# A change to a kernel

A Trainium2 kernel in raw Bass. Each change is traced through the code before it is run; then its result is given, and at the end why.

## The inputs

From the reference program:

~~~python
kernel_name = 'mk_gnn_ffn_d1_gnn_r8_6e23d5'
~~~

The reference program's inputs, by name, type and shape:

~~~text
x: float32 [6250, 256]
src: int32 [100000]
dst: int32 [100000]
edge_attr_256: float32 [100000, 256]
L0_gnn_W1: float32 [512, 256]
L0_gnn_b1: float32 [256]
L0_gnn_W2: float32 [256, 256]
L0_gnn_b2: float32 [256]
L0_gnn_W3: float32 [256, 256]
L0_gnn_b3: float32 [256]
L0_ffn_W_fx: float32 [256, 512]
L0_ffn_b_fx: float32 [512]
L0_ffn_W_x: float32 [256, 512]
L0_ffn_b_x: float32 [512]
L0_ffn_W_slice: float32 [64, 64]
L0_ffn_b_slice: float32 [64]
L0_ffn_W_q: float32 [64, 64]
L0_ffn_W_k: float32 [64, 64]
L0_ffn_W_v: float32 [64, 64]
L0_ffn_W_out: float32 [512, 256]
L0_ffn_b_out: float32 [256]
L0_ffn_temperature: float32 [1, 8, 1, 1]
~~~

## The kernel

This version passes the check below. Parts that the changes do not touch are left out, as marked.

~~~python
from contextlib import ExitStack
import concourse.bass as bass
from concourse import mybir
F32 = mybir.dt.float32
BF16 = mybir.dt.bfloat16
I32 = mybir.dt.int32
U16 = mybir.dt.uint16
ALU = mybir.AluOpType
ACT = mybir.ActivationFunctionType
AX = mybir.AxisListType
P = 128
UNROLL = 4
WINDOW = 32
CHUNK_GROUPS = 4
ROWS_PER_PART = 2
SUBTILES = CHUNK_GROUPS * ROWS_PER_PART
# ... lines 17 to 22 stand in the diff
CREDIT = 16
TWOS = 40
FOURS = 84
LAST_P = 112
# ... lines 27 to 32 stand in the diff
    return not isinstance(t, int) or t < n
def sums_ahead(c, groups):
    if isinstance(c, int):
        return 2 * min(c, TWOS) + CHUNK_GROUPS * max(0, c - TWOS)
    return c * 2 if groups == 2 else c * CHUNK_GROUPS - 2 * TWOS
def run_batches(eng, step):
    def trip(i, groups, parts, what):
        for h in range(2):
            step(i * 2 + h, h, i, groups, parts, what)
    trip(0, 2, P, "x")
    trip(1, 2, P, "x")
    with eng.Fori(2, TWOS // UNROLL) as i:
        trip(i, 2, P, "x")
    with eng.Fori(TWOS // UNROLL, X_TRIPS - 1) as i:
# ... lines 47 to 57 stand in the diff
        step(t, t % UNROLL, t // UNROLL)
    with eng.Fori(peel_front, peel_front + loop_trips) as i:
        for s in range(UNROLL):
            step(i * UNROLL + s, s, i)
    for t in range((peel_front + loop_trips) * UNROLL, total):
        step(t, t % UNROLL, t // UNROLL)
def build(nc, x, dst, edges, w1, b1, w2, b2, w3, b3, w_fx, b_fx, w_x, b_x, w_slice, b_slice,
          w_q, w_k, w_v, w_out, b_out, temperature, out):
    N, F = x.shape
    E = edges.shape[0]
    KF = F // P
    H = temperature.shape[1]
    D, G = w_slice.shape
    S = H * G
    PAIRS = S // P
    TILES = -(-N // P)
    NPAD = TILES * P
    LAST_ROWS = N - (TILES - 1) * P
    CHUNK_EDGES = P * SUBTILES
    LAST_EDGES = LAST_P * SUBTILES
    LAST_GROUP = LAST_P * ROWS_PER_PART
    LOADED = 16 * CHUNK_GROUPS
    E_LAST = FOURS * CHUNK_EDGES
    CHUNKS = FOURS + -(-(E - E_LAST) // LAST_EDGES)
    FULL_CHUNKS = CHUNKS - 1
    E_TAIL = E_LAST + (FULL_CHUNKS - FOURS) * LAST_EDGES
    TAIL_WHOLE = (E - E_TAIL) // LAST_GROUP
    TAIL_GROUPS = TAIL_WHOLE + 1
    TAIL_PARTS = (E - E_TAIL - TAIL_WHOLE * LAST_GROUP) // ROWS_PER_PART
    FEW = CHUNKS - FOURS
    BATCHES = CHUNKS // 2
    X_PAIRS = (-(-N // P) - 1) // 2
# ... lines 90 to 92 left out
    AGG = WIDE * WIDES
# ... lines 94 to 96 left out
    MLP_CHUNKS = (TILES - 1) // 4
# ... lines 98 to 100 left out
    with ExitStack() as ctx:
        def sb(name, shape, dt=F32):
            return ctx.enter_context(nc.sbuf_tensor(name, shape, dt))
        def sem(name):
            return ctx.enter_context(nc.semaphore(name))
        x_sb = sb("x_sb", [P, TILES, F])
        big = sb("big", [P, KF * AGG + KF * NPAD])
        agg = big[:, 0:KF * AGG].rearrange("p (h n) -> p h n", h=KF)
        h1x = big[:, KF * AGG:].rearrange("p (h n) -> p h n", h=KF)
# ... lines 110 to 113 left out
        below = tmp[:, 8000:8000 + SUBTILES * (CHUNKS - TWOS)].rearrange("p (c t) -> p c t", t=SUBTILES)
        steps_of = tmp[:, 8600:8600 + 2 * H1E_TILES].rearrange("p (a i) -> p a i", a=2)
        ring_mem = sb("ring_mem", [P, UNROLL * CHUNK_GROUPS * ROWS_PER_PART * F])
        ring = ring_mem[:, :].rearrange("p (s g k f) -> p s g k f", s=UNROLL, g=CHUNK_GROUPS, k=ROWS_PER_PART)
# ... lines 118 to 125 stand in the diff
        wqkv = part(4352, 384).rearrange("p (w n) -> p w n", w=3)
        bfx_col = part(4736, 4)
# ... lines 128 to 134 stand in the diff
        tok = part(1536, 256)
        k_t = part(1792, 256)
        ones = part(7936, P // 2)
        att_mx = part(8000, 4)
        att_sm = part(8004, 4)
        att_rc = part(8008, 4)
        q_blk = part(5888, 512).rearrange("p (j n) -> p j n", j=PAIRS)
        v_blk = part(6400, 512).rearrange("p (j n) -> p j n", j=PAIRS)
# ... lines 143 to 149 stand in the diff
        wc = side[:, 0:1024].rearrange("p (k n) -> p k n", k=KF)
        w2_sb = side[:, 1024:1536].rearrange("p (k n) -> p k n", k=KF)
        w1b_sb = side[:, 1536:2048].rearrange("p (k n) -> p k n", k=KF)
        c_bc = side[:, 1536:2048]
        m_blk = side[:, 2048:3072].rearrange("p (j n) -> p j n", j=PAIRS)
        halves = side[:, 2048:3072].bitcast(U16).rearrange("p (b h n) -> p b h n", b=2, h=2)
        early = side[:, 0:2048].rearrange("p (b n) -> p b n", b=UNROLL)
        w3_sb = part(2048, 512).rearrange("p (k n) -> p k n", k=KF)
# ... lines 158 to 162 left out
        wx = [part(4096, 512), part(7424, 512)]
        wx_t = part(6400, 1024).rearrange("p (k j n) -> p k j n", k=KF, j=PAIRS)
        bx_rep = side[:, 2048:2560].rearrange("p (j n) -> p j n", j=PAIRS)
        fold_mem = part(7936, 256)
        blk_s = fold_mem[:, 0:128]
# ... lines 168 to 171 left out
        ident = sb("ident", [P, P])
# ... lines 173 to 179 left out
        far_one = sb("far_one", [P, 1])
# ... lines 181 to 183 left out
        b2_sb = sb("b2_sb", [P, KF])
# ... lines 185 to 193 left out
        mv4 = sb("mv4", [P, UNROLL, 2])
        eps = sb("eps", [P, UNROLL])
        mean2 = sb("mean2", [P, TILES])
        rstd2 = sb("rstd2", [P, TILES])
# ... lines 198 to 207 left out
        ps = ctx.enter_context(nc.psum_tensor("ps", [P, 8, 512], F32))
# ... lines 209 to 216 left out
        w2_in = sem("w2_in")
        w3_in = sem("w3_in")
        b3_in = sem("b3_in")
# ... lines 220 to 229 left out
        win_psum = sem("win_psum")
        win_ready = sem("win_ready")
        sums_ready = sem("sums_ready")
        groups_added = sem("groups_added")
# ... lines 234 to 238 left out
        xn1_ready = sem("xn1_ready")
# ... lines 240 to 243 left out
        wx_ready = sem("wx_ready")
# ... lines 245 to 247 left out
        gen_hot = sem("gen_hot")
        gen_sums = sem("gen_sums")
        gen_added = sem("gen_added")
# ... lines 251 to 257 stand in the diff
        h1e_added = sem("h1e_added")
        h1_ready = sem("h1_ready")
        l2_psum = sem("l2_psum")
        h2_ready = sem("h2_ready")
        l3_psum = sem("l3_psum")
        x2_ready = sem("x2_ready")
        bn2_done = sem("bn2_done")
        mv2_ready = sem("mv2_ready")
        mean2_ready = sem("mean2_ready")
        var2_ready = sem("var2_ready")
        rstd2_ready = sem("rstd2_ready")
        fold_v = sem("fold_v")
        fold_t = sem("fold_t")
# ... lines 271 to 300 left out
        def tiles_of(t0, n):
            return x_sb[:, bass.ds(t0, n), :]
        @block.sync
        def _(sp):
            def load_chunk(c, s, groups, parts, done):
                if parts == P:
                    rows = edges[bass.ds(c * CHUNK_EDGES, CHUNK_EDGES), :]
# ... lines 308 to 337 left out
            def batch(b, h, i, groups, parts, what):
                for j in range(2):
                    c, s = b * 2 + j, h * 2 + j
                    if past(c, UNROLL):
                        sp.wait_ge(win_psum, c - (UNROLL - 1))
# ... lines 343 to 345 left out
                        tail_chunk(s, edge_in[s])
                    if isinstance(c, int) and c == 0:
                        rest_of_dst()
# ... lines 349 to 354 stand in the diff
                    sp.dma_start(tiles_of(b * 2, 2),
                                 x[bass.ds(b * (2 * P), 2 * P), :].rearrange("(t p) f -> p t f", p=P)
                                 ).then_inc(x_in, 16)
                if isinstance(b, int) and b == X_PAIRS + 2:
                    sp.dma_start(w1b_sb, w1[F:2 * F, :].rearrange("(k p) n -> p k n", p=P)).then_inc(w1b_in, 16)
                    sp.dma_start(w2_sb, w2.rearrange("(k p) n -> p k n", p=P)).then_inc(w2_in, 16)
            run_batches(sp, batch)
# ... lines 362 to 368 stand in the diff
            sp.dma_start(bsl_bc, b_slice.rearrange("(a g) -> a g", a=1).broadcast_to([P, G])).then_inc(fold_in, 16)
            sp.dma_start(temp_bc, temperature.rearrange("a h b c -> a (h b c)").broadcast_to([P, H])
                         ).then_inc(fold_in, 16)
            sp.wait_ge(blk_clear, 1)
            for hh in range(2):
                sp.dma_start(blk_s[hh * D:(hh + 1) * D, hh * G:(hh + 1) * G], w_slice).then_inc(fold_in, 16)
# ... lines 375 to 431 left out
        def _(pool):
# ... lines 433 to 446 left out
            pool.memset(rel[96:P, FOURS:CHUNKS, :], 0.0).then_inc(rel_clear, 1)
# ... lines 448 to 454 left out
            def rstd(mv, dest, n, ready, tiles_ready, step_sem, done, count):
                pool.wait_ge(ready, tiles_ready)
                pool.tensor_tensor(var_e[:, 0:n], mv, eps[:, 0:n], ALU.add).then_inc(step_sem, 1)
                pool.wait_ge(step_sem, count)
                pool.tensor_tensor(dest, var_e[:, 0:n], half[:, 0:n], ALU.pow).then_inc(done, 1)
            def ln_pair(i, n):
                pool.wait_ge(mv1_ready, i * 2 + n)
                if past(i, 1):
                    pool.wait_ge(xn1_ready, i * 2)
                pool.tensor_tensor(var_e[:, 0:n], mv1[:, 0:n, 1], eps[:, 0:n], ALU.add)
                pool.tensor_tensor(shift1[:, 0:n], mv1[:, 0:n, 0], minus[:, 0:n], ALU.mult).then_inc(var1_ready, 1)
                pool.wait_ge(var1_ready, i + 1)
# ... lines 467 to 503 stand in the diff
            def soft_step(t, s, i):
                if before(t, TILES):
                    pool.wait_ge(max_ready, t + 1)
                    v = soft[:, s, :].rearrange("p (h g) -> p h g", h=H)
# ... lines 508 to 515 stand in the diff
                    pool.tensor_tensor(sw_sum, sw_sum, soft[:, (s - 1) % UNROLL, :], ALU.add).then_inc(sw_summed, 1)
            run_steps(pool, soft_step, TILES + 1, 1, (TILES - 1) // UNROLL - 1)
            pool.wait_ge(xn_used, TILES)
# ... lines 519 to 524 left out
            def residual(t, s, i):
                if past(t, UNROLL):
                    pool.wait_ge(y_ready, t - UNROLL + 1)
                pool.tensor_tensor(xo[:, s, :], x_sb[:, bass.ds(t, 1), :].rearrange("p a f -> p (a f)"),
                                   bout_bc, ALU.add).then_inc(xo_ready, 1)
            run_steps(pool, residual, TILES, 1, MLP_CHUNKS - 1)
        @block.scalar
        def _(act):
            act.dma_start(w1a_sb[:, :, :], w1[0:F, :].rearrange("(k p) n -> p k n", p=P)).then_inc(mlp_in, 16)
            act.dma_start(b1_sb[:, :], b1.rearrange("(m p) -> p m", p=P), allow_slow_non_contiguous=True).then_inc(mlp_in, 16)
            act.dma_start(b2_sb[:, :], b2.rearrange("(m p) -> p m", p=P), allow_slow_non_contiguous=True).then_inc(mlp_in, 16)
            act.wait_ge(agg_clear, 1)
            act.activation(big[:, 0:CLEAR_A], zero[:, 0:1].broadcast_to([P, CLEAR_A]), ACT.Copy).then_inc(agg_clear, 1)
            act.wait_ge(mlp_in, 16 * 3)
            def norm_rows(i, n):
                act.wait_ge(rstd1_ready, i + 1)
                for a in range(n):
                    act.activation(xn[:, a, :], x_sb[:, bass.ds(i * 2 + a, 1), :].rearrange("p a f -> p (a f)"),
                                   ACT.Identity, bias=shift1[:, a:a + 1], scale=rstd1[:, a:a + 1]).then_inc(xn1_ready, 1)
            def copy_ln_t(i, n):
                act.wait_ge(ln_tp, i + 1)
                act.activation(ln_t[:, :, 0:n * P], ps[:, 4, :].rearrange("p (k c) -> p k c", k=KF)[:, :, 0:n * P],
                               ACT.Copy).then_inc(ln_t_ready, 1)
            def copy_h1x(i, n):
                for m in range(KF):
                    act.wait_ge(h1x_psum, i * 2 + (m + 1))
# ... lines 551 to 556 stand in the diff
                act.activation(win_sb[:, h, 0:cols], ps[:, SUM_BANKS[h], 0:cols], ACT.Copy).then_inc(win_ready, 1)
                if what == "x":
                    if past(b, 3):
                        copy_h1x(b - 3, 1 if isinstance(b, int) and b == X_PAIRS + 3 else 2)
                    if past(b, 2) and before(b, X_PAIRS + 3):
                        copy_ln_t(b - 2, 1 if isinstance(b, int) and b == X_PAIRS + 2 else 2)
                    if past(b, 1) and before(b, X_PAIRS + 1):
# ... lines 564 to 603 stand in the diff
                               ACT.Copy).then_inc(xn_t_ready, 1)
            def soft_step(t, s, i):
                if past(t, 2):
# ... lines 607 to 609 left out
                    act.activation(halves[:, s % 2], words(soft[:, (s - 2) % UNROLL, :]), ACT.Copy).then_inc(split_ready, 1)
                if before(t, TILES - 1):
                    if past(t, 1):
                        act.wait_ge(logits_ready, t)
                    copy_xn_t(t + 1, (s + 1) % 2)
# ... lines 615 to 624 stand in the diff
            act.wait_ge(xn_used, TILES)
            act.activation(s_t[:, 1, :], ps[:, 5, :], ACT.Copy).then_inc(att_a, 1)
            act.wait_ge(biased, TILES)
# ... lines 628 to 633 left out
            act.activation(q_blk[0:D, :, 0:G], ps[0:D, 0, 0:PAIRS * G].rearrange("p (j g) -> p j g", j=PAIRS),
                           ACT.Copy, scale=SCALE).then_inc(att_a, 1)
            act.wait_ge(att_p, 3)
            for hh in range(2):
                act.activation(v_blk[hh * D:(hh + 1) * D, :, hh * G:(hh + 1) * G],
                               ps[hh * D:(hh + 1) * D, 7, 0:PAIRS * G].rearrange("p (j g) -> p j g", j=PAIRS),
                               ACT.Copy).then_inc(att_a, 1)
            act.wait_ge(att_v, 11)
            act.activation(att, att, ACT.Exp).then_inc(att_a, 1)
            for b in range(2):
                act.wait_ge(att_t, 5 + b)
                act.activation(vw[:, 2 * b:2 * b + 2, :], ps[:, 4 + b, :].rearrange("p (j f) -> p j f", f=F),
                               ACT.Copy).then_inc(att_a, 1)
# ... lines 647 to 664 left out
        def _(dve):
# ... lines 666 to 670 left out
            def one_hot(c, b):
                where = rel[:, bass.ds(c, 1), :].rearrange("p c t -> p (c t)")
                shape = [P, SUBTILES, WINDOW]
                dve.tensor_tensor(hot[:, b], iota_w[:, :].unsqueeze(1).broadcast_to(shape),
                                  where.unsqueeze(2).broadcast_to(shape), ALU.is_equal).then_inc(hot_ready, 1)
# ... lines 676 to 698 left out
                one_hot(c, c)
            dve.wait_ge(consts, 6)
            dve.tensor_scalar(row_ok[:, :], row_no[:, :], float(LAST_ROWS), None, ALU.is_lt).then_inc(groups_added, CREDIT)
# ... lines 702 to 707 stand in the diff
            dve.wait_ge(dst_in, 16 * 5)
            relative(FOURS - TWOS, base_two, dst_two, rel_two, 0)
            relative(FEW, base_few, dst_few[:, 0:LAST_EDGES], rel_few, 1)
            dve.wait_ge(agg_clear, 3)
            dve.wait_ge(prep_v, bases_one)
            def rest_of_table():
# ... lines 714 to 718 left out
                dve.wait_ge(prep_v, into_bases(FOURS, FEW, CHUNK_GROUPS, 5, 304))
                late = rel[:, TWOS:CHUNKS, :]
                dve.wait_ge(prep_v, then(dve.tensor_scalar(below, late, 0.0, 8192.0, ALU.is_lt, ALU.mult)))
                dve.wait_ge(prep_v, then(dve.tensor_tensor(late, late, below, ALU.add)))
# ... lines 723 to 740 left out
            def add_h1e(i, m, n=4, bank=None):
                at = ps[:, H1E_BANKS[m], 0:n * P] if bank is None else ps[:, bank + m, 0:n * P]
                cols = h1x[:, m, bass.ds(i * 4 * P, n * P)]
                dve.wait_ge(h1e_psum, i * 2 + (m + 1))
                dve.tensor_tensor(cols, cols, at, ALU.add).then_inc(h1e_added, 1)
            def batch(b, h, i, groups, parts, what):
                if isinstance(b, int) and b == 2:
                    rest_of_table()
                if before(b, BATCHES - 2):
                    dve.wait_ge(win_psum, b * 2 + 2)
                    for j in range(2):
                        one_hot(b * 2 + (UNROLL + j), h * 2 + j)
                if what == "h1":
                    if h == 0:
                        dve.wait_ge(h1x_ready, 2 * (X_PAIRS + 1))
                    add_h1e(i - H1E_TRIP, h)
                if h == 0:
                    n_regs = UNROLL * groups
                    dve.load(base_regs[0:n_regs], base_i[0:1, bass.ds(sums_ahead(b * 2, groups), n_regs)])
# ... lines 760 to 763 left out
                for j in range(2):
                    c = b * 2 + j
                    for g in range(groups if before(c, FULL_CHUNKS) else TAIL_GROUPS):
                        dve.wait_ge(groups_added, sums_ahead(c, groups) + (CREDIT + g))
                        win = agg[:, :, bass.ds(base_of[(h * 2 + j) * groups + g], WINDOW)]
                        col, q = (0, j * 2 + g) if groups == 2 else (j * F, g)
                        found = turned_sums[:, col:col + F].rearrange("p (k n) -> p k n", k=KF)
                        dve.tensor_tensor(win, win, found[:, :, q * WINDOW:(q + 1) * WINDOW],
                                          ALU.add).then_inc(groups_added, 1)
# ... lines 773 to 781 left out
                if isinstance(b, int) and b == X_PAIRS:
                    dve.wait_ge(x_tail_in, 16)
                    norm_stats(X_PAIRS, 0)
                    dve.wait_ge(rstd1_ready, X_PAIRS)
                    norm_sums(X_PAIRS, 1)
# ... lines 787 to 792 stand in the diff
                                      ALU.add).then_inc(gen_v, 1)
                dve.wait_ge(gen_h1, 1)
                dve.wait_ge(gen_v, 512 // WINDOW)
                dve.drain().then_inc(gen_group, 1)
                STEPS = 1 + WIDES
                PER_CHUNK = 3 + 2 * STEPS
                def far_chunk(c, steps):
# ... lines 800 to 802 left out
                    dve.tensor_scalar(g_cov, rel[:, bass.ds(c, 1), :].rearrange("p c t -> p (c t)"),
                                      float(WINDOW), float(4 * AGG), ALU.is_lt, ALU.mult).then_inc(gen_v, 1)
                    dve.wait_ge(gen_v, ahead + 2)
                    dve.tensor_tensor(g_abs, g_abs, g_cov, ALU.add).then_inc(gen_v, 1)
                    for half_of, tiles in enumerate(steps):
                        made = half_of * WIDES
                        dve.wait_ge(gen_v, ahead + (3 + half_of * STEPS))
                        dve.tensor_scalar(g_win, g_abs, float(WIDE), None, ALU.add).then_inc(gen_v, 1)
                        with dve.Fori(0, WIDES) as w:
# ... lines 812 to 819 left out
                            dve.tensor_tensor(view, view, ps[:, 0:2, 0:WIDE], ALU.add).then_inc(gen_added, 1)
# ... lines 821 to 824 left out
                far_chunk(FULL_CHUNKS, [range(0, UNROLL), range(UNROLL, UNROLL + ROWS_PER_PART)])
                with dve.Fori(0, H1E_TILES) as i:
                    dve.wait_ge(gen_l1, i + 1)
# ... lines 828 to 853 stand in the diff
            def fold_step(ins):
                ins.then_inc(fold_v, 1)
                folded[0] += 1
                return folded[0]
# ... lines 858 to 881 stand in the diff
                dve.tensor_scalar(xn[:, s, :], x_sb[:, bass.ds(t, 1), :].rearrange("p a f -> p (a f)"),
# ... lines 883 to 890 stand in the diff
                    normalise(t + 1, (s + 1) % UNROLL)
                if before(t, TILES):
# ... lines 893 to 897 left out
                    dve.tensor_tensor(soft[:, s, :], ps[:, s % 2, :], c_bc, ALU.add).then_inc(biased, 1)
                    dve.wait_ge(biased, t + 1)
                    dve.tensor_reduce(mx[:, s, :], heads(soft[:, s, :]), AX.X, ALU.max).then_inc(max_ready, 1)
                if past(t, 1):
                    r = (s - 1) % UNROLL
                    dve.wait_ge(exp_ready, t)
                    dve.tensor_reduce(sm[:, r, :], heads(soft[:, r, :]), AX.X, ALU.add).then_inc(total_ready, 1)
# ... lines 905 to 907 left out
                    out, by = heads(soft[:, r, :]), rc[:, r, :].unsqueeze(2).broadcast_to([P, H, G])
                    if isinstance(t, int) and t == TILES:
# ... lines 910 to 920 stand in the diff
            def att_step(ins):
                ins.then_inc(att_v, 1)
# ... lines 923 to 974 left out
        def _(pe):
            mm = nc.tensor.matmul
            tr = nc.tensor.transpose
# ... lines 978 to 1009 left out
            def window_sums(b, h, i, groups, parts):
# ... lines 1011 to 1015 left out
                if groups == 2:
# ... lines 1017 to 1020 left out
                    last.then_inc(win_psum, 2)
                    return
                for j in range(2):
                    tail = not before(b * 2 + j, FULL_CHUNKS)
                    if j == 1:
                        pe.wait_ge(edge_in[h * 2 + 1], loaded - (16 * (CHUNK_GROUPS - TAIL_GROUPS) if tail else 0))
                    for n in range(per):
                        for g in range(TAIL_GROUPS if tail else groups):
                            rows = TAIL_PARTS if tail and g == TAIL_WHOLE else parts
                            last = one_sum(b, h, j, g, g * per + n, g, j * F, rows, n == 0, n == per - 1)
                    last.then_inc(win_psum, 1)
            def turn(b, h, groups):
                pe.wait_ge(win_ready, b + 1)
                if past(b, 2):
                    pe.wait_ge(groups_added, sums_ahead(b * 2 - 2, groups) + CREDIT)
# ... lines 1036 to 1038 left out
            def first_layer_edges(i, m, n=4, bank=None):
                to = ps[:, H1E_BANKS[m], 0:n * P] if bank is None else ps[:, bank + m, 0:n * P]
                for k in range(KF):
# ... lines 1042 to 1047 stand in the diff
                    pe.wait_ge(prep_v, 22)
                    pe.wait_ge(mlp_in, 16 * 3)
                if what == "x":
# ... lines 1051 to 1054 left out
                else:
                    if h == 0:
                        pe.wait_ge(w1b_in, 16)
                        pe.wait_ge(h1x_ready, 2 * (X_PAIRS + 1))
# ... lines 1059 to 1064 stand in the diff
                if isinstance(b, int) and b == 2:
                    far_row()
                if isinstance(b, int) and b == 3:
                    pe.wait_ge(prep_v, 27)
                    far_reg.append(pe.value_load(far_i[0:1, 0:1], min_val=0, max_val=1))
            def ln_transposes(i, n):
                pe.wait_ge(xn1_ready, i * 2 + n)
# ... lines 1072 to 1086 left out
            def far_chunk(c, steps, parts, loads):
                for half_of, tiles in enumerate(steps):
                    with pe.Fori(0, WIDES) as w:
# ... lines 1090 to 1092 left out
                        for h in range(KF):
                            for t in tiles:
                                rows = parts[half_of]
# ... lines 1096 to 1100 left out
            with pe.If(far_reg[0] > 0):
# ... lines 1102 to 1107 left out
                pe.wait_ge(gen_group, CHUNKS + 1)
                with pe.Fori(0, H1E_TILES) as i:
                    pe.wait_ge(gen_h1, i + 1)
# ... lines 1111 to 1183 stand in the diff
                    last = tr(ps[:, 2 + s % 2, k * P:(k + 1) * P], xn[:, s, k * P:(k + 1) * P], ident[:, :])
                last.then_inc(tp_ready, 1)
            def soft_step(t, s, i):
# ... lines 1187 to 1199 left out
                if before(t, TILES):
# ... lines 1201 to 1203 left out
                    for k in range(KF):
                        last = mm(ps[:, s % 2, :], lhsT=xn_t[:, s % 2, k, :], rhs=wc[:, k, :],
                                  start=(k == 0), stop=(k == KF - 1))
# ... lines 1207 to 1217 stand in the diff
            pe.wait_ge(att_clear, 1)
            pe.wait_ge(sw_summed, TILES + 1)
            by_head = sw_sum.rearrange("p (j h g) -> p h j g", j=PAIRS, h=2)
# ... lines 1221 to 1224 left out
            for k in range(KF):
# ... lines 1226 to 1229 left out
                for j in range(PAIRS):
                    for hh in range(2):
                        cols = slice((2 * j + hh) * G, (2 * j + hh + 1) * G)
# ... lines 1233 to 1236 left out
            for n, bank in enumerate((0, 3, 7)):
                mm(ps[:, bank, 0:PAIRS * G], lhsT=wqkv[:, n, :], rhs=tok, start=True, stop=True).then_inc(att_p, 1)
# ... lines 1239 to 1259 left out
            def project(t, s, i):
# ... lines 1261 to 1263 left out
                for j in range(PAIRS):
# ... lines 1265 to 1268 left out
                    rows = (stage if past(t, UNROLL) else early)[:, s, j * P:(j + 1) * P]
# ... lines 1270 to 1287 left out
~~~

## The check

Each version is built for the chip and then run in the instruction-level simulator with its race detector on. The run must end, and the outputs must be finite and agree with the reference within bounds. A version can fail by a data race, a semaphore race, a deadlock, NaN or inf, wrong values, a read of memory that it has not written, or a refusal by the build. The simulator fills memory that was never written with NaN and refuses most reads of bytes that still belong to an earlier tile.

## Change 1, to the kernel above

~~~diff
--- before.py
+++ after.py
@@ -17,6 +17,7 @@
 SUM_BANKS = (0, 1)
 TURN_BANKS = (2, 3)
 H1E_BANKS = (6, 7)
+L3_BANKS = (4, 6)
 M_BANKS = (4, 6, 5, 7)
 EPS_LN = 1e-5
 EPS_NORM = 1e-5
@@ -27,6 +28,8 @@
 X_TRIPS = 13
 H1E_TRIP = 14
 H1E_TILES = 11
+H2_TILES = H1E_TILES - 1
+H2_CREDIT = 2
 def past(t, n):
     return not isinstance(t, int) or t >= n
 def before(t, n):
@@ -47,11 +50,12 @@
         trip(i, 4, P, "x")
     trip(X_TRIPS - 1, 4, P, "x")
     trip(X_TRIPS, 4, P, "x")
-    with eng.Fori(H1E_TRIP, FOURS // UNROLL) as i:
-        trip(i, 4, P, "h1")
+    trip(H1E_TRIP, 4, P, "h1")
+    with eng.Fori(H1E_TRIP + 1, FOURS // UNROLL) as i:
+        trip(i, 4, P, "h2")
     with eng.Fori(FOURS // UNROLL, H1E_TRIP + H1E_TILES - 1) as i:
-        trip(i, 4, LAST_P, "h1")
-    trip(H1E_TRIP + H1E_TILES - 1, 4, LAST_P, "h1")
+        trip(i, 4, LAST_P, "h2")
+    trip(H1E_TRIP + H1E_TILES - 1, 4, LAST_P, "h2")
 def run_steps(eng, step, total, peel_front, loop_trips):
     first = peel_front * UNROLL
     for t in range(first):
@@ -118,8 +122,7 @@
         ring8 = ring_mem[:, :].rearrange("p (s t f) -> p s t f", s=UNROLL, t=SUBTILES)
         def part(start, size):
             return ring_mem[:, start:start + size]
-        h1_t = part(0, 1024).rearrange("p (m n) -> p m n", m=KF)
-        h2_t = part(1024, 1024).rearrange("p (m n) -> p m n", m=KF)
+        hid = agg
         wfx_sb = part(2048, 1024).rearrange("p (k n) -> p k n", k=KF)
         wout_sb = part(3072, 1024).rearrange("p (j n) -> p j n", j=PAIRS)
         bout_bc = part(4096, 256)
@@ -128,7 +131,7 @@
         sw_sum = part(4864, 512)
         soft = part(5376, 2048).rearrange("p (b n) -> p b n", b=UNROLL)
         xn_t = part(7424, 512).rearrange("p (b k n) -> p b k n", b=2, k=KF)
-        b3_bc = sw_sum[:, 0:F]
+        b3_bc = sb("b3_bc", [P, F])[:, :]
         s_t = part(0, 1024).rearrange("p (k n) -> p k n", k=KF)
         den = part(1024, 256)
         raw = part(1280, 256)
@@ -143,7 +146,7 @@
         att = part(6912, 256)
         a_blk = part(7424, 512).rearrange("p (j n) -> p j n", j=PAIRS)
         stage = soft
-        o_sb = h1_t.rearrange("p m n -> p (m n)").rearrange("p (b f) -> p b f", b=UNROLL)
+        o_sb = part(0, 1024).rearrange("p (b f) -> p b f", b=UNROLL)
         side = sb("side", [P, 3072])
         hot = side[:, 0:UNROLL * SUBTILES * WINDOW].rearrange("p (b t n) -> p b t n", b=UNROLL, t=SUBTILES)
         win_sb = side[:, 2048:3072].rearrange("p (b n) -> p b n", b=2)
@@ -251,7 +254,9 @@
         gen_group = sem("gen_group")
         gen_l1 = sem("gen_l1")
         gen_h1 = sem("gen_h1")
-        far_done = sem("far_done")
+        gen_relu = sem("gen_relu")
+        gen_l2 = sem("gen_l2")
+        gen_h2 = sem("gen_h2")
         wx_in = sem("wx_in")
         xb3_ready = sem("xb3_ready")
         h1e_psum = sem("h1e_psum")
@@ -349,6 +354,7 @@
                 if isinstance(b, int) and b == 1:
                     sp.wait_ge(x_clear, 1)
                     sp.dma_start(x_sb[0:LAST_ROWS, TILES - 1, :], x[(TILES - 1) * P:N, :]).then_inc(x_tail_in, 16)
+                    sp.dma_start(b3_bc, b3.rearrange("(a n) -> a n", a=1).broadcast_to([P, F])).then_inc(b3_in, 16)
                 if what == "x" and before(b, X_PAIRS):
                     if past(b, 1):
                         sp.wait_ge(x_in, b * 16)
@@ -362,7 +368,6 @@
             sp.wait_ge(win_psum, CHUNKS - 2)
             sp.dma_start(w3_sb, w3.rearrange("(k p) n -> p k n", p=P)).then_inc(w3_in, 16)
             sp.wait_ge(win_psum, CHUNKS)
-            sp.dma_start(b3_bc, b3.rearrange("(a n) -> a n", a=1).broadcast_to([P, F])).then_inc(b3_in, 16)
             for k in range(KF):
                 sp.dma_start(wx[k], w_x[k * P:(k + 1) * P, :]).then_inc(wx_in, 16)
             sp.dma_start(bx_col, b_x.rearrange("(j p) -> p j", p=P), allow_slow_non_contiguous=True).then_inc(fold_in, 16)
@@ -467,37 +472,32 @@
                 pool.tensor_tensor(rstd1[:, 0:n], var_e[:, 0:n], half[:, 0:n], ALU.pow).then_inc(pow1_ready, 1)
                 pool.wait_ge(pow1_ready, i + 1)
                 pool.tensor_tensor(shift1[:, 0:n], shift1[:, 0:n], rstd1[:, 0:n], ALU.mult).then_inc(rstd1_ready, 1)
+            def add_b3(i, n):
+                pool.wait_ge(xn1_ready, i * 2 + n)
+                pool.tensor_tensor(tiles_of(i * 2, n), tiles_of(i * 2, n),
+                                   b3_bc.unsqueeze(1).broadcast_to([P, n, F]), ALU.add).then_inc(xb3_ready, 1)
             ln_pair(0, 2)
+            pool.wait_ge(b3_in, 16)
             with pool.Fori(1, X_PAIRS) as i:
                 ln_pair(i, 2)
+                add_b3(i - 1, 2)
             ln_pair(X_PAIRS, 1)
+            add_b3(X_PAIRS - 1, 2)
+            add_b3(X_PAIRS, 1)
             pool.wait_ge(win_psum, CHUNKS)
             pool.memset(blk_s, 0.0).then_inc(blk_clear, 1)
-            pool.wait_ge(xn1_ready, TILES)
-            pool.wait_ge(b3_in, 16)
-            def add_b3(i, n):
-                pool.tensor_tensor(tiles_of(i * 4, n), tiles_of(i * 4, n),
-                                   b3_bc.unsqueeze(1).broadcast_to([P, n, F]), ALU.add).then_inc(xb3_ready, 1)
-            def rstd_chunk(i, n):
-                rstd(mv4[:, 0:n, 1], rstd2[:, bass.ds(i * 4, n)], n, mv2_ready, i * 4 + n, var2_ready,
-                     rstd2_ready, i + 1)
-            add_b3(0, 4)
-            add_b3(1, 4)
-            rstd_chunk(0, 4)
-            with pool.Fori(1, 3) as i:
-                add_b3(i + 1, 4)
-                pool.wait_ge(rstd2_ready, i)
-                rstd_chunk(i, 4)
+            def rstd_chunk(step, i, n, seen):
+                if past(step, 1):
+                    pool.wait_ge(rstd2_ready, step)
+                rstd(mv4[:, 0:n, 1], rstd2[:, bass.ds(i * 4, n)], n, mv2_ready, seen, var2_ready, rstd2_ready, step + 1)
+            for i in range(3):
+                rstd_chunk(i, i, 4, i * 4 + 4)
             pool.wait_ge(fold_t, 1)
             pool.memset(wqkv, 0.0).then_inc(late_clear, 1)
-            with pool.Fori(3, MLP_CHUNKS - 1) as i:
-                add_b3(i + 1, 4)
-                pool.wait_ge(rstd2_ready, i)
-                rstd_chunk(i, 4)
-            add_b3(MLP_CHUNKS, 1)
-            pool.wait_ge(rstd2_ready, MLP_CHUNKS - 1)
-            rstd_chunk(MLP_CHUNKS - 1, 4)
-            pool.wait_ge(xb3_ready, MLP_CHUNKS + 1)
+            with pool.Fori(3, MLP_CHUNKS - 2) as i:
+                rstd_chunk(i, i, 4, i * 4 + 4)
+            rstd_chunk(MLP_CHUNKS - 2, MLP_CHUNKS, 1, TILES - 8)
+            rstd_chunk(MLP_CHUNKS - 1, MLP_CHUNKS - 2, 4, TILES - 4)
             pool.memset(sw_sum, 0.0).then_inc(sw_summed, 1)
             pool.wait_ge(fold_v, 7)
             pool.memset(ones, 1.0).then_inc(att_clear, 1)
@@ -508,8 +508,7 @@
                     pool.tensor_tensor(v, v, mx[:, s, :].unsqueeze(2).broadcast_to([P, H, G]),
                                        ALU.subtract).then_inc(shifted, 1)
                 if isinstance(t, int) and t == 0:
-                    pool.wait_ge(rstd2_ready, MLP_CHUNKS)
-                    rstd_chunk(MLP_CHUNKS, 1)
+                    rstd_chunk(MLP_CHUNKS, MLP_CHUNKS - 1, 4, TILES)
                 if past(t, 1) and before(t, TILES + 1):
                     pool.wait_ge(sw_ready, t)
                     pool.wait_ge(sw_summed, t)
@@ -551,6 +550,15 @@
                     act.activation(h1x[:, m, bass.ds(i * 2 * P, n * P)], ps[:, 5 + m, 0:n * P],
                                    ACT.Identity, bias=b1_sb[:, m:m + 1]).then_inc(h1x_ready, 1)
             far_reg = []
+            def relu_one(i, cols):
+                act.wait_ge(h1e_added, i * 2 + 3)
+                act.activation(hid[:, :, bass.ds(i * 4 * P, cols)], h1x[:, :, bass.ds(i * 4 * P, cols)],
+                               ACT.Relu).then_inc(h1_ready, 1)
+            def relu_two(i, cols, halves):
+                act.wait_ge(l2_psum, i + 1)
+                for m in range(KF):
+                    act.activation(hid[:, m, bass.ds(i * 4 * P, cols)], halves[m], ACT.Relu,
+                                   bias=b2_sb[:, m:m + 1]).then_inc(h2_ready, 1)
             def evacuate(b, h, i, groups, parts, what):
                 cols = groups // 2 * F
                 act.wait_ge(win_psum, b * 2 + 2)
@@ -564,40 +572,33 @@
                         norm_rows(b - 1, 2)
                     if isinstance(b, int) and b == X_PAIRS + 1:
                         norm_rows(X_PAIRS, 1)
+                elif h == 1:
+                    relu_one(i - H1E_TRIP, 4 * P)
+                    if what == "h2":
+                        relu_two(i - (H1E_TRIP + 1), 4 * P, [ps[:, 4 + m, :] for m in range(KF)])
                 if isinstance(b, int) and b == X_PAIRS + 3:
                     far_reg.append(act.value_load(far_i[0:1, 0:1], min_val=0, max_val=1))
             run_batches(act, evacuate)
-            def relu_one(i, cols):
-                act.wait_ge(h1e_added, i * 2 + 3)
-                if past(i, 1):
-                    act.wait_ge(l2_psum, i)
-                act.activation(h1_t[:, :, 0:cols], h1x[:, :, bass.ds(i * 4 * P, cols)], ACT.Relu).then_inc(h1_ready, 1)
-            def relu_two(i, cols, halves):
-                act.wait_ge(l2_psum, i + 1)
-                if past(i, 1):
-                    act.wait_ge(l3_psum, i)
-                for m in range(KF):
-                    act.activation(h2_t[:, m, 0:cols], halves[m], ACT.Relu,
-                                   bias=b2_sb[:, m:m + 1]).then_inc(h2_ready, 1)
-            def l2_banks(parity):
-                return [ps[:, 2 * parity + m, :] for m in range(KF)]
-            act.wait_ge(win_psum, CHUNKS - 2)
             with act.If(far_reg[0] > 0):
-                act.wait_ge(far_done, 1)
-            relu_one(0, 4 * P)
-            for i in range(3):
-                relu_one(i + 1, 4 * P)
-                relu_two(i, 4 * P, l2_banks(i % 2))
-                if i == 1:
-                    act.wait_ge(fold_t, 1)
-                    for k in range(KF):
-                        act.activation(wx_t[:, k].rearrange("p j n -> p (j n)"), ps[:, 6 + k, :], ACT.Copy
-                                       ).then_inc(wx_ready, 1)
-            with act.Fori(0, (MLP_CHUNKS - 4) // 2) as j:
-                for a in (1, 0):
-                    i = j * 2 + (4 - a)
-                    relu_one(i + 1, 4 * P)
-                    relu_two(i, 4 * P, l2_banks(a))
+                with act.Fori(0, H1E_TILES) as i:
+                    act.wait_ge(gen_h1, i + 2)
+                    act.activation(hid[:, :, bass.ds(i * 4 * P, 4 * P)], h1x[:, :, bass.ds(i * 4 * P, 4 * P)],
+                                   ACT.Relu).then_inc(gen_relu, 1)
+                act.wait_ge(gen_relu, H1E_TILES)
+                act.drain().then_inc(gen_h2, 1)
+                with act.Fori(0, H2_TILES) as i:
+                    act.wait_ge(gen_l2, i + 1)
+                    act.activation(hid[:, 0, bass.ds(i * 4 * P, 4 * P)], ps[:, 4, :], ACT.Relu, bias=b2_sb[:, 0:1])
+                    act.activation(hid[:, 1, bass.ds(i * 4 * P, 4 * P)], ps[:, 5, :], ACT.Relu,
+                                   bias=b2_sb[:, 1:2]).then_inc(gen_h2, 1)
+            relu_two(MLP_CHUNKS - 2, 4 * P, [ps[:, m, :] for m in range(KF)])
+            relu_one(MLP_CHUNKS - 1, 4 * P)
+            relu_one(MLP_CHUNKS, P)
+            act.wait_ge(fold_t, 1)
+            for k in range(KF):
+                act.activation(wx_t[:, k].rearrange("p j n -> p (j n)"), ps[:, 2 + k, :], ACT.Copy).then_inc(wx_ready, 1)
+            relu_two(MLP_CHUNKS - 1, 4 * P, [ps[:, m, :] for m in range(KF)])
+            relu_two(MLP_CHUNKS, P, [ps[:, 0, m * P:(m + 1) * P] for m in range(KF)])
             def copy_xn_t(t, b):
                 act.wait_ge(tp_ready, t + 1)
                 act.activation(xn_t[:, b], ps[:, 2 + b, 0:2 * P].rearrange("p (k n) -> p k n", k=KF),
@@ -615,10 +616,7 @@
                 if before(t, TILES):
                     act.wait_ge(shifted, t + 1)
                     act.activation(soft[:, s, :], soft[:, s, :], ACT.Exp).then_inc(exp_ready, 1)
-            relu_one(MLP_CHUNKS, P)
-            relu_two(MLP_CHUNKS - 1, 4 * P, l2_banks((MLP_CHUNKS - 1) % 2))
             copy_xn_t(0, 0)
-            relu_two(MLP_CHUNKS, P, [ps[:, 1, m * P:(m + 1) * P] for m in range(KF)])
             run_steps(act, soft_step, TILES + 2, 2, (TILES - 1) // UNROLL - 2)
             def merge_early(t):
                 act.activation(words(early[:, t, :]), sw_t[:, t], ACT.Copy).then_inc(staged, 1)
@@ -702,6 +700,7 @@
             bases_one = into_bases(0, TWOS, 2, 7, 0)
             dve.wait_ge(lowest_ready, 2)
             dve.tensor_scalar(steps_of, steps_of, 0.0, float(UNROLL * P), ALU.is_le, ALU.mult).then_inc(lowest_ready, 1)
+            dve.memset(far_one[:, :], 0.0).then_inc(h2_ready, H2_CREDIT)
             dve.wait_ge(lowest_ready, 3)
             dve.tensor_reduce(lowest[:, :], steps_of, AX.X, ALU.add).then_inc(h1e_added, 1)
             dve.wait_ge(h1e_added, 1)
@@ -787,6 +786,8 @@
             run_batches(dve, batch)
             with dve.If(far_reg[0] > 0):
                 dve.wait_ge(groups_added, CREDIT + ALL_SUMS)
+                dve.wait_ge(h1_ready, H1E_TILES)
+                dve.wait_ge(h2_ready, 2 * H2_TILES + H2_CREDIT)
                 dve.memset(agg[:, :, 0:H1E_NODES], 0.0).then_inc(gen_h1, 1)
                 for n in range(512 // WINDOW):
                     dve.tensor_scalar(g_iota[:, n * WINDOW:(n + 1) * WINDOW], iota_w[:, :], float(n * WINDOW), None,
@@ -828,26 +829,26 @@
                     cols = h1x[:, :, bass.ds(i * 4 * P, 4 * P)]
                     dve.tensor_tensor(cols, cols, ps[:, 6:8, :], ALU.add).then_inc(gen_h1, 1)
                 dve.wait_ge(gen_h1, H1E_TILES + 1)
-                dve.drain().then_inc(far_done, 1)
-            def residual(i, n):
-                if past(i, 1):
-                    dve.wait_ge(var2_ready, i)
-                dve.wait_ge(xb3_ready, i + 1)
-                dve.wait_ge(l3_psum, i + 1)
+            def residual(step, i, n, bank, seen):
+                if past(step, 1):
+                    dve.wait_ge(var2_ready, step)
+                dve.wait_ge(l3_psum, step + 1)
                 rows = tiles_of(i * 4, n)
-                dve.tensor_tensor(rows, rows, ps[:, 4:6, :].rearrange("p b (t f) -> p (b t) f", f=F)[:, 0:n, :],
-                                  ALU.add).then_inc(x2_ready, 1)
+                found = ps[:, bank:bank + (n + 1) // 2, :].rearrange("p b (t f) -> p (b t) f", f=F)[:, 0:n, :]
+                dve.tensor_tensor(rows, rows, found, ALU.add).then_inc(x2_ready, 1)
                 dve.wait_ge(consts, 6)
-                dve.wait_ge(x2_ready, i + 1)
+                dve.wait_ge(x2_ready, step + 1)
                 for a in range(n):
                     dve.bn_stats(bn6[:, a, :], x_sb[:, bass.ds(i * 4 + a, 1), :].rearrange("p a f -> p (a f)")
                                  ).then_inc(bn2_done, 1)
-                dve.wait_ge(bn2_done, i * 4 + n)
+                dve.wait_ge(bn2_done, seen)
                 dve.tensor_copy(carrier[:, :], bn6[:, 0, 0:1])
                 for a in range(n):
                     dve.bn_aggr(mv4[:, a, :], bn6[:, a, :]).then_inc(mv2_ready, 1)
-                dve.wait_ge(mv2_ready, i * 4 + n)
+                dve.wait_ge(mv2_ready, seen)
                 dve.tensor_copy(mean2[:, bass.ds(i * 4, n)], mv4[:, 0:n, 0]).then_inc(mean2_ready, 1)
+            def full_residual(i, parity):
+                residual(i, i, 4, L3_BANKS[parity], i * 4 + 4)
             def heads(v):
                 return v.rearrange("p (h g) -> p h g", h=H)
             folded = [0]
@@ -858,24 +859,27 @@
             for m in range(KF):
                 add_h1e(MLP_CHUNKS - 1, m)
             for m in range(KF):
-                add_h1e(MLP_CHUNKS, m, n=1, bank=4)
+                add_h1e(MLP_CHUNKS, m, n=1, bank=2)
             dve.wait_ge(fold_in, 16 * 5)
             dve.wait_ge(fold_v, fold_step(dve.tensor_scalar(inv_temp, temp_bc, 0.1, 5.0, ALU.max, ALU.min)))
             fold_step(dve.reciprocal(inv_temp, inv_temp))
             fold_step(dve.tensor_copy(bx_rep, bx_col.unsqueeze(2).broadcast_to([P, PAIRS, P])))
             inv_all = inv_temp.unsqueeze(2).broadcast_to([P, H, G])
-            residual(0, 4)
-            residual(1, 4)
+            dve.wait_ge(xb3_ready, X_PAIRS + 1)
+            for i in range(4):
+                full_residual(i, i % 2)
             dve.wait_ge(fold_t, 2)
             for k in range(KF):
-                fold_step(dve.tensor_tensor(heads(wc[:, k, :]), heads(ps[:, 6 + k, :]), inv_all, ALU.mult))
-            residual(2, 4)
+                fold_step(dve.tensor_tensor(heads(wc[:, k, :]), heads(ps[:, 2 + k, :]), inv_all, ALU.mult))
+            full_residual(4, 0)
+            full_residual(5, 1)
             dve.wait_ge(fold_t, 3)
-            dve.wait_ge(fold_v, fold_step(dve.tensor_tensor(heads(c_bc), heads(ps[:, 6, :]),
+            dve.wait_ge(fold_v, fold_step(dve.tensor_tensor(heads(c_bc), heads(ps[:, 2, :]),
                                                             bsl_bc.unsqueeze(1).broadcast_to([P, H, G]), ALU.add)))
             fold_step(dve.tensor_tensor(heads(c_bc), heads(c_bc), inv_all, ALU.mult))
-            with dve.Fori(3, MLP_CHUNKS - 1) as i:
-                residual(i, 4)
+            with dve.Fori(3, MLP_CHUNKS // 2 - 1) as j:
+                for a in range(2):
+                    full_residual(j * 2 + a, a)
             def normalise(t, s):
                 if past(t, UNROLL):
                     dve.wait_ge(xn_used, t - UNROLL + 1)
@@ -883,8 +887,6 @@
                                   mean2[:, bass.ds(t, 1)], rstd2[:, bass.ds(t, 1)], ALU.subtract, ALU.mult
                                   ).then_inc(xn2_ready, 1)
             def soft_step(t, s, i):
-                if isinstance(t, int) and t == 1:
-                    residual(MLP_CHUNKS, 1)
                 if isinstance(t, int) and t == 3:
                     dve.wait_ge(rstd2_ready, MLP_CHUNKS + 1)
                 if past(t, 1) and before(t, TILES - 1):
@@ -910,11 +912,12 @@
                         dve.scalar_tensor_tensor(out, out, row_ok[:, 0:1], by, ALU.mult, ALU.mult).then_inc(sw_ready, 1)
                     else:
                         dve.tensor_tensor(out, out, by, ALU.mult).then_inc(sw_ready, 1)
-            dve.wait_ge(rstd2_ready, MLP_CHUNKS - 1)
-            dve.wait_ge(fold_t, 3)
+            dve.wait_ge(rstd2_ready, MLP_CHUNKS - 3)
             normalise(0, 0)
             normalise(1, 1)
-            residual(MLP_CHUNKS - 1, 4)
+            residual(MLP_CHUNKS - 2, MLP_CHUNKS, 1, 3, TILES - 8)
+            residual(MLP_CHUNKS - 1, MLP_CHUNKS - 2, 4, L3_BANKS[0], TILES - 4)
+            residual(MLP_CHUNKS, MLP_CHUNKS - 1, 4, L3_BANKS[1], TILES)
             dve.wait_ge(fold_v, 7)
             run_steps(dve, soft_step, TILES + 1, 1, (TILES - 1) // UNROLL - 1)
             n_att = [0]
@@ -1042,6 +1045,11 @@
                     last = mm(to, lhsT=w1b_sb[:, k, m * P:(m + 1) * P], rhs=agg[:, k, bass.ds(i * 4 * P, n * P)],
                               start=(k == 0), stop=(k == KF - 1))
                 return last
+            def second_layer(i, m, to, cols):
+                for k in range(KF):
+                    last = mm(to, lhsT=w2_sb[:, k, m * P:(m + 1) * P], rhs=hid[:, k, bass.ds(i * 4 * P, cols)],
+                              start=(k == 0), stop=(k == KF - 1))
+                return last
             def batch(b, h, i, groups, parts, what):
                 window_sums(b, h, i, groups, parts)
                 if isinstance(b, int) and b == 2:
@@ -1059,6 +1067,14 @@
                         pe.wait_ge(groups_added, sums_ahead(b * 2, groups) + CREDIT)
                     pe.wait_ge(h1e_added, (i - H1E_TRIP) * 2 + 1)
                     first_layer_edges(i - H1E_TRIP, h).then_inc(h1e_psum, 1)
+                    if what == "h2":
+                        if h == 0:
+                            pe.wait_ge(w2_in, 16)
+                            pe.wait_ge(h1_ready, i - H1E_TRIP)
+                        pe.wait_ge(h2_ready, (i - H1E_TRIP) * 2 + (H2_CREDIT - 3 + h))
+                        last = second_layer(i - (H1E_TRIP + 1), h, ps[:, 4 + h, :], 4 * P)
+                        if h == KF - 1:
+                            last.then_inc(l2_psum, 1)
                 turn(b, h, groups)
                 if isinstance(b, int) and b == 1:
                     rest_of_table()
@@ -1111,73 +1127,76 @@
                     for m in range(KF):
                         last = first_layer_edges(i, m)
                     last.then_inc(gen_l1, 1)
+                pe.wait_ge(gen_relu, H1E_TILES)
+                with pe.Fori(0, H2_TILES) as i:
+                    pe.wait_ge(gen_h2, i + 1)
+                    for m in range(KF):
+                        last = second_layer(i, m, ps[:, 4 + m, :], 4 * P)
+                    last.then_inc(gen_l2, 1)
+                pe.wait_ge(gen_h2, H2_TILES + 1)
             def layer2(i, cols, halves):
                 pe.wait_ge(h1_ready, i + 1)
-                if past(i, 2):
-                    pe.wait_ge(h2_ready, i * 2 - 2)
                 for m in range(KF):
-                    for k in range(KF):
-                        last = mm(halves[m], lhsT=w2_sb[:, k, m * P:(m + 1) * P],
-                                  rhs=h1_t[:, k, 0:cols], start=(k == 0), stop=(k == KF - 1))
+                    last = second_layer(i, m, halves[m], cols)
                 last.then_inc(l2_psum, 1)
-            def layer3(i, n):
-                pe.wait_ge(h2_ready, i * 2 + 2)
-                if past(i, 1):
-                    pe.wait_ge(x2_ready, i)
+            def layer3(step, i, n, bank):
+                if past(step, 2):
+                    pe.wait_ge(x2_ready, step - 1)
                 for a in range(n):
                     for k in range(KF):
-                        last = mm(ps[:, 4 + a // 2, (a % 2) * F:(a % 2 + 1) * F],
-                                  lhsT=h2_t[:, k, a * P:(a + 1) * P], rhs=w3_sb[:, k, :],
+                        last = mm(ps[:, bank + a // 2, (a % 2) * F:(a % 2 + 1) * F],
+                                  lhsT=hid[:, k, (i * 4 + a) * P:(i * 4 + a + 1) * P], rhs=w3_sb[:, k, :],
                                   start=(k == 0), stop=(k == KF - 1))
                 last.then_inc(l3_psum, 1)
-            def l2_banks(parity):
-                return [ps[:, 2 * parity + m, :] for m in range(KF)]
+            def full_layer3(i, parity):
+                layer3(i, i, 4, L3_BANKS[parity])
             def fold_transposes():
                 pe.wait_ge(wx_in, 16 * KF)
-                pe.wait_ge(h1e_added, 2 * MLP_CHUNKS + 1)
+                pe.wait_ge(h1e_added, 2 * (MLP_CHUNKS + 1) + 1)
                 for k in range(KF):
                     for j in range(PAIRS):
-                        last = tr(ps[:, 6 + k, j * P:(j + 1) * P], wx[k][:, j * P:(j + 1) * P], ident[:, :])
+                        last = tr(ps[:, 2 + k, j * P:(j + 1) * P], wx[k][:, j * P:(j + 1) * P], ident[:, :])
                 last.then_inc(fold_t, 1)
             def fold_weights():
                 pe.wait_ge(wx_ready, KF)
                 pe.wait_ge(fold_in, 16 * 5)
                 for j in range(PAIRS):
                     for k in range(KF):
-                        last = mm(ps[:, 6 + k, j * P:(j + 1) * P], lhsT=wx_t[:, k, j, :], rhs=blk_s, start=True, stop=True)
+                        last = mm(ps[:, 2 + k, j * P:(j + 1) * P], lhsT=wx_t[:, k, j, :], rhs=blk_s, start=True, stop=True)
                 last.then_inc(fold_t, 1)
             def fold_biases():
                 pe.wait_ge(fold_v, 5)
                 for j in range(PAIRS):
-                    last = mm(ps[:, 6, j * P:(j + 1) * P], lhsT=bx_rep[:, j, :], rhs=blk_s, start=True, stop=True)
+                    last = mm(ps[:, 2, j * P:(j + 1) * P], lhsT=bx_rep[:, j, :], rhs=blk_s, start=True, stop=True)
                 last.then_inc(fold_t, 1)
-            pe.wait_ge(w2_in, 16)
-            pe.wait_ge(groups_added, sums_ahead(CHUNKS - 2, CHUNK_GROUPS) + CREDIT)
-            layer2(0, 4 * P, l2_banks(0))
+            layer2(MLP_CHUNKS - 2, 4 * P, [ps[:, m, :] for m in range(KF)])
             pe.wait_ge(groups_added, CREDIT + ALL_SUMS)
             pe.wait_ge(h1e_added, 2 * H1E_TILES + 1)
             for m in range(KF):
                 first_layer_edges(MLP_CHUNKS - 1, m).then_inc(h1e_psum, 1)
             for m in range(KF):
-                first_layer_edges(MLP_CHUNKS, m, n=1, bank=4).then_inc(h1e_psum, 1)
-            layer2(1, 4 * P, l2_banks(1))
+                first_layer_edges(MLP_CHUNKS, m, n=1, bank=2).then_inc(h1e_psum, 1)
             pe.wait_ge(w3_in, 16)
-            pe.wait_ge(h1e_added, 2 * (MLP_CHUNKS + 1) + 1)
-            layer3(0, 4)
+            pe.wait_ge(h2_ready, 2 * H2_TILES + H2_CREDIT)
+            full_layer3(0, 0)
+            pe.wait_ge(h1e_added, 2 * MLP_CHUNKS + 1)
+            full_layer3(1, 1)
             fold_transposes()
-            layer2(2, 4 * P, l2_banks(0))
-            layer3(1, 4)
+            pe.wait_ge(h2_ready, 2 * (H2_TILES + 1) + H2_CREDIT)
+            layer2(MLP_CHUNKS - 1, 4 * P, [ps[:, m, :] for m in range(KF)])
+            full_layer3(2, 0)
+            full_layer3(3, 1)
             fold_weights()
-            layer2(3, 4 * P, l2_banks(1))
-            layer3(2, 4)
+            pe.wait_ge(h2_ready, 2 * (H2_TILES + 2) + H2_CREDIT)
+            layer2(MLP_CHUNKS, P, [ps[:, 0, m * P:(m + 1) * P] for m in range(KF)])
+            full_layer3(4, 0)
+            full_layer3(5, 1)
             fold_biases()
-            with pe.Fori(0, (MLP_CHUNKS - 4) // 2) as j:
-                for a in (0, 1):
-                    i = j * 2 + (4 + a)
-                    layer2(i, 4 * P, l2_banks(a))
-                    layer3(i - 1, 4)
-            layer2(MLP_CHUNKS, P, [ps[:, 1, m * P:(m + 1) * P] for m in range(KF)])
-            layer3(MLP_CHUNKS - 1, 4)
+            for i in range(6, MLP_CHUNKS - 2):
+                full_layer3(i, i % 2)
+            pe.wait_ge(h2_ready, 2 * (MLP_CHUNKS + 1) + H2_CREDIT)
+            layer3(MLP_CHUNKS - 2, MLP_CHUNKS, 1, 3)
+            layer3(MLP_CHUNKS - 1, MLP_CHUNKS - 2, 4, L3_BANKS[0])
             def tp_rows(t, s):
                 pe.wait_ge(xn2_ready, t + 1)
                 for k in range(KF):
@@ -1207,11 +1226,10 @@
                     last.then_inc(logits_ready, 1)
                 if isinstance(t, int) and t == TILES - 1:
                     token_sums(1)
-                if isinstance(t, int) and t == 0:
-                    layer3(MLP_CHUNKS, 1)
                 if before(t, TILES - 1):
                     tp_rows(t + 1, (s + 1) % UNROLL)
             tp_rows(0, 0)
+            layer3(MLP_CHUNKS, MLP_CHUNKS - 1, 4, L3_BANKS[1])
             pe.wait_ge(fold_v, 7)
             run_steps(pe, soft_step, TILES + 3, 2, (TILES - 1) // UNROLL - 2)
             pe.wait_ge(late_in, 16 * 10)
~~~

### Trace

1. Hunks in diff order.
 - Constants: `L3_BANKS`, `H2_TILES` = 10, `H2_CREDIT` = 2.
 - `run_batches`: trip 14 is peeled with "h1"; trips 15 to 24 now carry `what` = "h2".
 - Buffers: `h1_t` and `h2_t` go, `hid = agg`; `b3_bc` gets its own [P, F] buffer; `o_sb` is respelled on the same bytes.
 - Semaphores: `far_done` goes; `gen_relu`, `gen_l2`, `gen_h2` come.
 - SP: the `b3_bc` load moves to batch 1.
 - Pool: `add_b3` works in pairs beside `ln_pair`; `rstd_chunk` is reordered by step.
 - ACT: `relu_one` and `relu_two` run inside `evacuate`; there is a new far branch and a new tail.
 - DVE: a credit memset on `far_one`, two waits before the agg memset, `residual` by step and bank, and folds read bank 2 and up.
 - PE: `second_layer` in `batch` (banks 4, 5), far loops, and a reordered tail with layer 3 in banks 4/5 and 6/7.

2. Constants. `trip(X_TRIPS)` issues batches 26 and 27, and the last x batch is X_PAIRS + 3, so X_PAIRS = 24, TILES = 49 and MLP_CHUNKS = 12. The last trip is 14 + 11 - 1 = 24, so batches run 0 to 49 and CHUNKS = 100. FOURS // UNROLL = 21, so the loops cover trips 15 to 20, 21 to 23, and the peeled 24.

3. Does moving the b3 add early disturb layer norm 1? `add_b3(i, n)` waits `xn1_ready` at i*2+n, which `norm_rows` raises after its read of each tile. Statistics of the pair come earlier still, since `rstd1_ready` gates `norm_rows`. `pool.wait_ge(b3_in, 16)` stands before the first add, and the load now targets its own bytes. For the last pair, `add_b3(24, 1)` waits 49 = TILES. The added space is 1 KiB per partition, less than a total could be formed for here.

4. Credit on `h2_ready`. The memset of `far_one` raises it to 2. PE at trip i, half h waits (i-14)*2 + (h-1). At trip 15 these are 1 and 2, met by the credit alone. At trip 16 they are 3 and 4, that is, `relu_two(0)` for m = 0 and m = 1, which frees banks 4 and 5. ACT increments only after `l2_psum`, which PE raises after passing its credit waits, so no two sources compete for the trip 15 waits. Other writers of `far_one` stand in left-out lines.

5. Banks 4 and 5 before trip 15. The x phase used bank 4 for `ln_t` and banks 5, 6 for h1x. PE waits `h1x_ready` at 2*25 = 50, the full count of `copy_h1x` (25 pair steps cover 49 tiles, two increments each). ACT issues `copy_ln_t` for a pair before its `copy_h1x`, and its queue is FIFO with the later copy's data depending on PE's use of `ln_t`. Banks are free.

6. In-place `hid`. `relu_two(t)` overwrites `hid` tile t once `l2_psum` reaches t+1. That is raised by the last matmul of m = 1, and matmuls complete in program order, so both m have read the tile. `relu_one(t)` waits `h1e_added` at 2t+3, after DVE consumed both edge sums, so PE has read agg tile t. Later windows into that tile depend on the base checks, whose lines are partly left out.

7. Who raises `h1e_added`? The reduce into `lowest` gives 1. Every further increment comes from `add_h1e`, `.then_inc(h1e_added, 1)`. The call for tiles 0 to 10 stands in the DVE `batch`:
   `if what == "h1":` / `if h == 0: dve.wait_ge(h1x_ready, ...)` / `add_h1e(i - H1E_TRIP, h)`.
 The question is whether this test was widened to cover "h2". The DVE hunks start at lines 702, 787, 828, 858, 883 and 910; none reaches this test, which lies between the printed `def add_h1e` and the `dve.load`. The line stays as printed. PE's counterpart is an `else:` after `if what == "x":`, and ACT's is `elif h == 1:`, so both accept "h2".

8. Could a left-out piece supply the calls? Lines 760 to 763 and 773 to 781 of that function are unseen. They belong to the passing version, in which "h2" never occurs, and there the printed call already makes both additions per trip. A second call in them would have doubled the count. Nothing there can recognise the new label.

9. Run by hand.
 - Trip 14 ("h1"): PE issues edge sums of tile 0 and `h1e_psum` = 2. DVE makes two adds, `h1e_added` = 3. ACT runs `relu_one(0)` (waits 3), `h1_ready` = 1.
 - Trip 15, batch 30: PE waits `h1e_added` >= 3, passes, writes bank 6; layer 2 of tile 0 goes into bank 4. DVE skips `add_h1e`. ACT only evacuates, since h = 0.
 - Batch 31: PE waits 3 again, writes bank 7 (`h1e_psum` = 4), layer 2 half 1, `l2_psum` = 1, then `turn` with `win_ready` >= 32, which ACT has raised. ACT now enters `relu_one(1)` and waits `h1e_added` >= 5. The value is 3.
 - Trip 16, batch 32: PE passes its window sums, then waits `h1e_added` >= (16-14)*2+1 = 5. It stops before `turn`.
 - DVE finishes batch 31 and reaches batch 32, whose adds read `turned_sums` from the turn PE never issues.

10. Can anything release this? DVE's next `add_h1e` is `add_h1e(MLP_CHUNKS - 1, m)` after `run_batches`, beyond all batches. DVE needs PE's turns to get there, PE needs `h1e_added` 5, and ACT needs the same value. SP waits on `win_psum` and Pool later on `win_psum` at CHUNKS; neither touches `h1e_added`. The cycle is closed on every schedule.

11. Remaining places, briefly. In the tail, PE waits `h2_ready` at 22 before layer 3 of tile 0, which matches credit 2 plus 2*10. The bank-2 fold waits `h1e_added` at 27 = 1 + 2*13, consistent only if all adds ran. The far branch's waits on `h1_ready` 11 are equally downstream. None of these is reached.

12. Weighing. The early b3 add, the credit and the in-place `hid` close on their printed waits, and no race turned up in trips 14 and 15. The certain fault is the DVE label test: ten trips lose their additions, `h1e_added` sticks at 3, and ACT at batch 31 and PE at batch 32 wait for 5. The forecast is a hang near trip 16.

Verdict before the run: it deadlocks (chance of passing: 3 in 100).

### Result

The version deadlocked.

~~~text
DeadlockException: Deadlock detected!
simulate(): machine quiescent with 8 timeline(s) still parked — deadlock:
  Core 0: DVE waits for PE, PE waits for DVE.
  The program has branches, so an instruction said to be still to come may never run.
  Core 0: DVE is stuck at I-2985 (RegisterAlu, just before kernel.py:770): sums_ready (Sem126) is 32 and must be >= 33. PE I-5013 (Matmult, kernel.py:1040) adds 1 on each pass of its loop, and PE is stuck in that loop at I-6337; 5 more instructions would add to it.
  Core 0: PE is stuck at I-6337 (FusedRegOps, just before kernel.py:1045): h1e_added (Sem154) is 3 and must be >= 5. DVE I-3740 (TensorTensor, kernel.py:744) would add 1, but comes 262 instructions after I-2985, where DVE is stuck; 3 more instructions would add to it.
  Core 0: ACT is stuck at I-6058 (FusedRegOps, just before kernel.py:555): h1e_added (Sem154) is 3 and must be >= 5. DVE I-3740 (TensorTensor, kernel.py:744) would add 1, but comes 262 instructions after I-2985, where DVE is stuck; 3 more instructions would add to it.
  Core 0: PL is stuck at I-815 (Memset, kernel.py:488): win_psum (Sem124) is 66 and must be >= 100. PE I-4937 (Matmult, kernel.py:1011) adds 1 on each pass of its loop, and PE is stuck in that loop at I-6337; 11 more instructions would add to it.
  Core 0: SP is stuck at I-5981 (FusedRegOps, just before kernel.py:313): win_psum (Sem124) is 66 and must be >= 67. PE I-4937 (Matmult, kernel.py:1011) adds 1 on each pa
~~~

## Trying a fix

Step 7 of the trace found this. PE and ACT are both stuck with `h1e_added` at 3 where 5 is needed, and DVE waits for `sums_ready` 33. Trips labelled "h2" skip `add_h1e` behind `if what == "h1":`. The test must admit both labels; PE's `else:` and ACT's `elif` already do.

~~~diff
--- before.py
+++ after.py
@@ -750,5 +750,5 @@
                     for j in range(2):
                         one_hot(b * 2 + (UNROLL + j), h * 2 + j)
-                if what == "h1":
+                if what != "x":
                     if h == 0:
                         dve.wait_ge(h1x_ready, 2 * (X_PAIRS + 1))
~~~

Trips 14 to 24 then make two additions each, so `h1e_added` reaches 1 + 22 = 23 after the batches and 27 after the two tail tiles, as PE and ACT wait. The new risk lies in what never ran: ReLU in place over `agg` while later windows are still added, the far branch and the reordered tail. Their printed counts close (`h2_ready` 22, 24, 26, 28; `TILES - 8` = 41), but the window bases rest partly on left-out lines, so a pass is likely rather than certain. Chance of passing: 82 in 100.

The patched version passed the check.

The run confirms that the deadlock is gone and that no fault shows behind it in the simulator; the patched version was not run on a chip. The patch cures the fault: the skipped additions into `h1x` are made again in trips 15 to 24, with no order added beyond the `add_h1e` path that trip 14 already took. It gives up no part of the change. No other printed label test needs mending. Before that run, the text listed ReLU over `agg` beside later window additions as never having run. That is true only in part: `relu_one(0)` ran in trip 14, and DVE added the windows of batches 30 and 31 after it; `relu_two` and the later tiles had not run. The lines that set `far_i`, which `far_reg` loads, are left out and no message shows its value, so the pass does not show that the far branch was taken.

## Why change 1 failed

The deciding rule comes from the code: a wait cannot end if the only remaining increments lie behind it. After trip 14 the next reachable `add_h1e` calls were those after `run_batches`, which DVE could not reach without PE's turns.

Before the change the equality test was safe, since every trip from 14 on was labelled "h1". A chip would hang too, since engines synchronise only through semaphores, as the Trainium skill's architecture page states. Not run on a chip.

The trace in hindsight. The forecast was right. Step 7 decided it by setting DVE's label test against those of PE and ACT, and steps 9 and 10 gave the order in which the engines stop. Step 8 argued about left-out lines, and the one-line repair bears out that they supply no additions for the new label. Steps 4 and 6 left the other writers of `far_one` and the window base checks to unseen lines. The passing run of the patched version shows no fault there in the simulator.

To carry over. When a change adds a new label to a shared trip schedule, check every engine's tests of the labels, old ones included. Then count each semaphore through the first relabelled trips, since an equality test left on one engine can drop its increments while the others wait for them.
